# Moving the pair-product reduction from VectorE to accumulating TensorE transposes, with the product buffers doubled and the PSUM-to-featT copy split

A Trainium2 kernel in raw Bass, reviewed for correctness before it was run.

## The reference

~~~python
import numpy as np
import jax
import jax.numpy as jnp
def _softmax(x, axis=-1):
    return jax.nn.softmax(x, axis=axis)
def _gelu(x):
    return jax.nn.gelu(x, approximate=True)
def _silu(x):
    return jax.nn.silu(x)
def _sigmoid(x):
    return jax.nn.sigmoid(x)
def _layernorm(x, axis=-1, eps=1e-05):
    m = jnp.mean(x, axis=axis, keepdims=True)
    v = jnp.var(x, axis=axis, keepdims=True)
    return (x - m) / jnp.sqrt(v + eps)
def _scatter_add(tgt, idx, src, axis=0):
    return tgt.at[idx].add(src)
def _segment_sum(src, seg, n):
    return jax.ops.segment_sum(src, seg, n)
kernel_name = 'mk_dlrm_tower_d1_rec_r8_5a7e67'
def setup_inputs(seed: int=0):
    np.random.seed(seed)
    _w = jnp.asarray
    def _rec_inputs():
        import jax
        import jax.numpy as jnp
        _tk = jax.random.key(seed)
        dense_ctx = jax.random.normal(jax.random.fold_in(_tk, 190), (2048, 16), jnp.float32)
        ids = jnp.stack([jax.random.randint(jax.random.fold_in(_tk, 200 + f), (2048,), 0, v, jnp.int32) for f, v in enumerate([1000, 12500, 125000, 1000, 1000, 1000, 1000, 1000, 1250, 125000, 1250, 1250, 12500, 125000, 1250, 125000, 125000, 1000, 1000, 12500, 1250, 1250, 1000, 1250, 12500, 12500, 1000, 1250, 12500, 12500, 125000, 1000])], axis=1)
        tbl_0 = 0.05 * jax.random.normal(jax.random.fold_in(_tk, 500 + 0), (1000, 16), jnp.float32)
        tbl_1 = 0.05 * jax.random.normal(jax.random.fold_in(_tk, 500 + 1), (12500, 16), jnp.float32)
        tbl_2 = 0.05 * jax.random.normal(jax.random.fold_in(_tk, 500 + 2), (125000, 16), jnp.float32)
        tbl_3 = 0.05 * jax.random.normal(jax.random.fold_in(_tk, 500 + 3), (1000, 16), jnp.float32)
        tbl_4 = 0.05 * jax.random.normal(jax.random.fold_in(_tk, 500 + 4), (1000, 16), jnp.float32)
        tbl_5 = 0.05 * jax.random.normal(jax.random.fold_in(_tk, 500 + 5), (1000, 16), jnp.float32)
        tbl_6 = 0.05 * jax.random.normal(jax.random.fold_in(_tk, 500 + 6), (1000, 16), jnp.float32)
        tbl_7 = 0.05 * jax.random.normal(jax.random.fold_in(_tk, 500 + 7), (1000, 16), jnp.float32)
        tbl_8 = 0.05 * jax.random.normal(jax.random.fold_in(_tk, 500 + 8), (1250, 16), jnp.float32)
        tbl_9 = 0.05 * jax.random.normal(jax.random.fold_in(_tk, 500 + 9), (125000, 16), jnp.float32)
        tbl_10 = 0.05 * jax.random.normal(jax.random.fold_in(_tk, 500 + 10), (1250, 16), jnp.float32)
        tbl_11 = 0.05 * jax.random.normal(jax.random.fold_in(_tk, 500 + 11), (1250, 16), jnp.float32)
        tbl_12 = 0.05 * jax.random.normal(jax.random.fold_in(_tk, 500 + 12), (12500, 16), jnp.float32)
        tbl_13 = 0.05 * jax.random.normal(jax.random.fold_in(_tk, 500 + 13), (125000, 16), jnp.float32)
        tbl_14 = 0.05 * jax.random.normal(jax.random.fold_in(_tk, 500 + 14), (1250, 16), jnp.float32)
        tbl_15 = 0.05 * jax.random.normal(jax.random.fold_in(_tk, 500 + 15), (125000, 16), jnp.float32)
        tbl_16 = 0.05 * jax.random.normal(jax.random.fold_in(_tk, 500 + 16), (125000, 16), jnp.float32)
        tbl_17 = 0.05 * jax.random.normal(jax.random.fold_in(_tk, 500 + 17), (1000, 16), jnp.float32)
        tbl_18 = 0.05 * jax.random.normal(jax.random.fold_in(_tk, 500 + 18), (1000, 16), jnp.float32)
        tbl_19 = 0.05 * jax.random.normal(jax.random.fold_in(_tk, 500 + 19), (12500, 16), jnp.float32)
        tbl_20 = 0.05 * jax.random.normal(jax.random.fold_in(_tk, 500 + 20), (1250, 16), jnp.float32)
        tbl_21 = 0.05 * jax.random.normal(jax.random.fold_in(_tk, 500 + 21), (1250, 16), jnp.float32)
        tbl_22 = 0.05 * jax.random.normal(jax.random.fold_in(_tk, 500 + 22), (1000, 16), jnp.float32)
        tbl_23 = 0.05 * jax.random.normal(jax.random.fold_in(_tk, 500 + 23), (1250, 16), jnp.float32)
        tbl_24 = 0.05 * jax.random.normal(jax.random.fold_in(_tk, 500 + 24), (12500, 16), jnp.float32)
        tbl_25 = 0.05 * jax.random.normal(jax.random.fold_in(_tk, 500 + 25), (12500, 16), jnp.float32)
        tbl_26 = 0.05 * jax.random.normal(jax.random.fold_in(_tk, 500 + 26), (1000, 16), jnp.float32)
        tbl_27 = 0.05 * jax.random.normal(jax.random.fold_in(_tk, 500 + 27), (1250, 16), jnp.float32)
        tbl_28 = 0.05 * jax.random.normal(jax.random.fold_in(_tk, 500 + 28), (12500, 16), jnp.float32)
        tbl_29 = 0.05 * jax.random.normal(jax.random.fold_in(_tk, 500 + 29), (12500, 16), jnp.float32)
        tbl_30 = 0.05 * jax.random.normal(jax.random.fold_in(_tk, 500 + 30), (125000, 16), jnp.float32)
        tbl_31 = 0.05 * jax.random.normal(jax.random.fold_in(_tk, 500 + 31), (1000, 16), jnp.float32)
        _rk = jax.random.fold_in(_tk, 7)
        W_top1 = 0.0441942 * jax.random.normal(jax.random.fold_in(_tk, 801), (512, 512), jnp.float32)
        W_top2 = 0.0441942 * jax.random.normal(jax.random.fold_in(_tk, 802), (512, 256), jnp.float32)
        W_top3 = 0.0625 * jax.random.normal(jax.random.fold_in(_tk, 803), (256, 1), jnp.float32)
        b_top1 = jnp.zeros((512,), jnp.float32)
        b_top2 = jnp.zeros((256,), jnp.float32)
        return (dense_ctx, ids, tbl_0, tbl_1, tbl_2, tbl_3, tbl_4, tbl_5, tbl_6, tbl_7, tbl_8, tbl_9, tbl_10, tbl_11, tbl_12, tbl_13, tbl_14, tbl_15, tbl_16, tbl_17, tbl_18, tbl_19, tbl_20, tbl_21, tbl_22, tbl_23, tbl_24, tbl_25, tbl_26, tbl_27, tbl_28, tbl_29, tbl_30, tbl_31, W_top1, b_top1, W_top2, b_top2, W_top3)
    dense_ctx, ids, tbl_0, tbl_1, tbl_2, tbl_3, tbl_4, tbl_5, tbl_6, tbl_7, tbl_8, tbl_9, tbl_10, tbl_11, tbl_12, tbl_13, tbl_14, tbl_15, tbl_16, tbl_17, tbl_18, tbl_19, tbl_20, tbl_21, tbl_22, tbl_23, tbl_24, tbl_25, tbl_26, tbl_27, tbl_28, tbl_29, tbl_30, tbl_31, W_top1, b_top1, W_top2, b_top2, W_top3 = _rec_inputs()
    def _L0_rec_setup():
        import jax, jax.numpy as jnp
        import numpy as np
        def _pair_indices(num_fields: int):
            row, col = ([], [])
            for i in range(num_fields - 1):
                for j in range(i + 1, num_fields):
                    row.append(i)
                    col.append(j)
            return (np.asarray(row, dtype=np.int32), np.asarray(col, dtype=np.int32))
        key = jax.random.key(seed)
        B, F, D = (2048, 32, 16)
        x = jax.random.normal(key, (B, F, D), dtype=jnp.float32)
        return {'x': x}
    _L0_rec_all = _L0_rec_setup()
    _L0_rec_in = {k: v for k, v in _L0_rec_all.items() if k in ()}
    del _L0_rec_all
    return {'dense_ctx': dense_ctx, 'ids': ids, 'tbl_0': tbl_0, 'tbl_1': tbl_1, 'tbl_2': tbl_2, 'tbl_3': tbl_3, 'tbl_4': tbl_4, 'tbl_5': tbl_5, 'tbl_6': tbl_6, 'tbl_7': tbl_7, 'tbl_8': tbl_8, 'tbl_9': tbl_9, 'tbl_10': tbl_10, 'tbl_11': tbl_11, 'tbl_12': tbl_12, 'tbl_13': tbl_13, 'tbl_14': tbl_14, 'tbl_15': tbl_15, 'tbl_16': tbl_16, 'tbl_17': tbl_17, 'tbl_18': tbl_18, 'tbl_19': tbl_19, 'tbl_20': tbl_20, 'tbl_21': tbl_21, 'tbl_22': tbl_22, 'tbl_23': tbl_23, 'tbl_24': tbl_24, 'tbl_25': tbl_25, 'tbl_26': tbl_26, 'tbl_27': tbl_27, 'tbl_28': tbl_28, 'tbl_29': tbl_29, 'tbl_30': tbl_30, 'tbl_31': tbl_31, 'W_top1': W_top1, 'b_top1': b_top1, 'W_top2': W_top2, 'b_top2': b_top2, 'W_top3': W_top3}
def reference(dense_ctx, ids, tbl_0, tbl_1, tbl_2, tbl_3, tbl_4, tbl_5, tbl_6, tbl_7, tbl_8, tbl_9, tbl_10, tbl_11, tbl_12, tbl_13, tbl_14, tbl_15, tbl_16, tbl_17, tbl_18, tbl_19, tbl_20, tbl_21, tbl_22, tbl_23, tbl_24, tbl_25, tbl_26, tbl_27, tbl_28, tbl_29, tbl_30, tbl_31, W_top1, b_top1, W_top2, b_top2, W_top3):
    import jax
    import jax.numpy as jnp
    def _L0_rec_ref(x):
        import jax, jax.numpy as jnp
        import numpy as np
        def _pair_indices(num_fields: int):
            row, col = ([], [])
            for i in range(num_fields - 1):
                for j in range(i + 1, num_fields):
                    row.append(i)
                    col.append(j)
            return (np.asarray(row, dtype=np.int32), np.asarray(col, dtype=np.int32))
        num_fields = x.shape[1]
        row, col = _pair_indices(num_fields)
        return jnp.sum(x[:, row, :] * x[:, col, :], axis=2)
    e = jnp.stack([tbl_0[ids[:, 0]], tbl_1[ids[:, 1]], tbl_2[ids[:, 2]], tbl_3[ids[:, 3]], tbl_4[ids[:, 4]], tbl_5[ids[:, 5]], tbl_6[ids[:, 6]], tbl_7[ids[:, 7]], tbl_8[ids[:, 8]], tbl_9[ids[:, 9]], tbl_10[ids[:, 10]], tbl_11[ids[:, 11]], tbl_12[ids[:, 12]], tbl_13[ids[:, 13]], tbl_14[ids[:, 14]], tbl_15[ids[:, 15]], tbl_16[ids[:, 16]], tbl_17[ids[:, 17]], tbl_18[ids[:, 18]], tbl_19[ids[:, 19]], tbl_20[ids[:, 20]], tbl_21[ids[:, 21]], tbl_22[ids[:, 22]], tbl_23[ids[:, 23]], tbl_24[ids[:, 24]], tbl_25[ids[:, 25]], tbl_26[ids[:, 26]], tbl_27[ids[:, 27]], tbl_28[ids[:, 28]], tbl_29[ids[:, 29]], tbl_30[ids[:, 30]], tbl_31[ids[:, 31]]], axis=1)
    z = _L0_rec_ref(e)
    z = z.reshape(z.shape[0], -1)
    h = jnp.concatenate([z, dense_ctx], axis=1)
    h = jnp.maximum(h @ W_top1 + b_top1, 0.0)
    h = jnp.maximum(h @ W_top2 + b_top2, 0.0)
    y = h @ W_top3
    return y
_drawn_inputs = setup_inputs
def setup_inputs(seed=0):
    import zlib
    import numpy as np
    out = dict(_drawn_inputs(seed))
    spreads = {'b_top1': (0.0, 0.1), 'b_top2': (0.0, 0.1)}
    factors = {'tbl_0': 4.938,
     'tbl_1': 4.823,
     'tbl_2': 4.627,
     'tbl_3': 4.486,
     'tbl_4': 3.969,
     'tbl_5': 5.084,
     'tbl_6': 4.379,
     'tbl_7': 4.032,
     'tbl_8': 4.652,
     'tbl_9': 4.4,
     'tbl_10': 4.424,
     'tbl_11': 4.3,
     'tbl_12': 4.211,
     'tbl_13': 4.053,
     'tbl_14': 4.747,
     'tbl_15': 4.431,
     'tbl_16': 4.121,
     'tbl_17': 4.773,
     'tbl_18': 4.191,
     'tbl_19': 4.4,
     'tbl_20': 4.221,
     'tbl_21': 4.446,
     'tbl_22': 4.568,
     'tbl_23': 4.702,
     'tbl_24': 4.664,
     'tbl_25': 4.218,
     'tbl_26': 4.504,
     'tbl_27': 4.493,
     'tbl_28': 4.703,
     'tbl_29': 4.443,
     'tbl_30': 4.5,
     'tbl_31': 4.818}
    for name, (base, spread) in spreads.items():
        noise = np.random.default_rng([zlib.crc32(name.encode()), seed]).standard_normal(out[name].shape)
        drawn = base * np.exp(spread * noise) if base else spread * noise
        out[name] = jnp.asarray(drawn.astype(out[name].dtype))
    for name, factor in factors.items():
        out[name] = (out[name] * factor).astype(out[name].dtype)
    return out
~~~

## The kernel before

This version passed the check below.

~~~python
def shifted_pairs(fields):
    pairs = []
    for k in range(1, fields // 2 + 1):
        for i in range(fields if 2 * k < fields else fields // 2):
            j = (i + k) % fields
            pairs.append((min(i, j), max(i, j)))
    return pairs
def build(nc, dense, ids, tables, w1, b1, w2, b2, w3, identity, out):
    import concourse.bass as bass
    from concourse import mybir
    from contextlib import ExitStack
    fp32, i32 = mybir.dt.float32, mybir.dt.int32
    ALU, ACT, AX = mybir.AluOpType, mybir.ActivationFunctionType, mybir.AxisListType
    P = 128
    B, F = ids.shape
    D = tables[0].shape[1]
    DENSE = dense.shape[1]
    H1, H2 = w2.shape
    NPAIR = F * (F - 1) // 2
    K1 = NPAIR + DENSE
    TILES = B // P
    GT = 4
    GROUPS = TILES // GT
    GB = GT * P
    KT1, KT2, KT3 = K1 // P, H1 // P, H2 // P
    SHIFTS = F // 2
    HALF = SHIFTS // 2
    WRAP = SHIFTS
    ROW = F * D
    ids_t = ids.rearrange("(u s p) f -> u s p f", p=P, s=2)
    dense_t = dense.rearrange("(u s p) f -> u s p f", p=P, s=2)
    ctx = ExitStack()
    with ctx:
        def sb(name, shape, dt=fp32):
            return ctx.enter_context(nc.sbuf_tensor(name, shape, dt))
        def pb(name, shape):
            return ctx.enter_context(nc.psum_tensor(name, shape, fp32))
        def sem(name):
            return ctx.enter_context(nc.semaphore(name))
        w1_sb = sb("w1_sb", [P, KT1, H1])
        w2_sb = sb("w2_sb", [P, KT2, H2])
        w3_sb = sb("w3_sb", [P, KT3])
        b1_sb = sb("b1_sb", [P, KT2])
        b2_sb = sb("b2_sb", [P, KT3])
        ident = sb("ident", [P, P])
        idx = [sb(f"idx{s}", [P, F], i32) for s in range(2)]
        emb = [sb(f"emb{s}", [P, (F + WRAP) * D]) for s in range(2)]
        prod = [sb(f"prod{s}", [P, HALF * ROW]) for s in range(2)]
        feat = [sb(f"feat{s}", [P, K1]) for s in range(2)]
        featT = sb("featT", [P, KT1, GB])
        h1 = sb("h1", [P, KT2, GB])
        h2 = sb("h2", [P, KT3, GB])
        y = sb("y", [1, B])
        ps_t = pb("ps_t", [P, KT1, P])
        ps_1 = [pb(f"ps_1{n}", [P, GB]) for n in range(KT2)]
        ps_2 = [pb(f"ps_2{n}", [P, GB]) for n in range(KT3)]
        ps_y = pb("ps_y", [P, GB])
        weights_in = sem("weights_in")
        idx_in = [sem(f"idx_in{s}") for s in range(2)]
        dense_in = [sem(f"dense_in{s}") for s in range(2)]
        gathered = [sem(f"gathered{s}") for s in range(2)]
        tiles_started = sem("tiles_started")
        wrapped = sem("wrapped")
        emb_slots = sem("emb_slots")
        feat_slots = sem("feat_slots")
        mult_a = sem("mult_a")
        mult_b = sem("mult_b")
        pairs_a = sem("pairs_a")
        pairs_b = sem("pairs_b")
        transposed = sem("transposed")
        featT_ready = sem("featT_ready")
        layer1 = sem("layer1")
        h1_ready = sem("h1_ready")
        layer2 = sem("layer2")
        h2_ready = sem("h2_ready")
        layer3 = sem("layer3")
        y_ready = sem("y_ready")
        stored = sem("stored")
        block = ctx.enter_context(nc.Block())
        @block.sync
        def _(sp):
            sp.sem_inc(feat_slots, 2)
            for tile_pair in range(1):
                for s in range(2):
                    sp.dma_start(idx[s][:, :], ids_t[0, s, :, :]).then_inc(idx_in[s], 16)
                    sp.dma_start(feat[s][:, NPAIR:K1], dense_t[0, s, :, :]).then_inc(dense_in[s], 16)
            sp.dma_start(ident[:, :], identity).then_inc(weights_in, 16)
            sp.dma_start(w1_sb[:, :, :], w1.rearrange("(k p) n -> p k n", p=P)).then_inc(weights_in, 16)
            sp.dma_start(w2_sb[:, :, :], w2.rearrange("(k p) n -> p k n", p=P)).then_inc(weights_in, 16)
            sp.dma_start(w3_sb[:, :], w3).then_inc(weights_in, 16)
            sp.dma_start(b1_sb[:, :], b1).then_inc(weights_in, 16)
            sp.dma_start(b2_sb[:, :], b2).then_inc(weights_in, 16)
            with sp.Fori(1, TILES // 2) as u:
                for s in range(2):
                    sp.wait_ge(gathered[s], u * (16 * F))
                    sp.dma_start(idx[s][:, :], ids_t[u, s, :, :]).then_inc(idx_in[s], 16)
                    sp.wait_ge(feat_slots, u * 2 + (s + 1))
                    sp.dma_start(feat[s][:, NPAIR:K1], dense_t[u, s, :, :]).then_inc(dense_in[s], 16)
            sp.wait_ge(y_ready, GROUPS)
            sp.dma_start(out.rearrange("b o -> o b"), y[0:1, :]).then_inc(stored, 16)
            sp.wait_ge(stored, 16)
        @block.gpsimd
        def _(pool):
            pool.sem_inc(emb_slots, 2)
            with pool.Fori(0, TILES, 2) as t:
                for s in range(2):
                    pool.wait_ge(idx_in[s], t * 8 + 16)
                    pool.wait_ge(emb_slots, t + (s + 1))
                    pool.sem_inc(tiles_started, 1)
                    for f in range(F):
                        nc.gpsimd.indirect_dma_start(
                            out=emb[s][:, f * D:(f + 1) * D], out_offset=None, in_=tables[f],
                            in_offset=bass.IndirectOffsetOnAxis(ap=idx[s][:, f:f + 1], axis=0),
                        ).then_inc(gathered[s], 16)
        def window(t, s, first, step, count, size):
            a = t[s][:, :]
            return bass.AP(a.tensor, a.offset + first, [list(a.ap[0]), [step, count], [1, size]])
        @block.vector
        def _(dve):
            with dve.Fori(0, TILES, 2) as t:
                for s in range(2):
                    e = emb[s]
                    dve.wait_ge(wrapped, t + (s + 1))
                    dve.wait_ge(gathered[s], t * (8 * F) + 16 * F)
                    nc.vector.tensor_tensor(
                        prod[0][:, :].rearrange("p (k r) -> p k r", k=HALF),
                        window(emb, s, 0, 0, HALF, ROW), window(emb, s, D, D, HALF, ROW), ALU.mult).then_inc(mult_a, 1)
                    nc.vector.tensor_tensor(
                        prod[1][:, 0:(HALF - 1) * ROW].rearrange("p (k r) -> p k r", k=HALF - 1),
                        window(emb, s, 0, 0, HALF - 1, ROW),
                        window(emb, s, (HALF + 1) * D, D, HALF - 1, ROW), ALU.mult).then_inc(mult_b, 1)
                    last = nc.vector.tensor_tensor(
                        prod[1][:, (HALF - 1) * ROW:(HALF - 1) * ROW + ROW // 2],
                        e[:, 0:ROW // 2], e[:, ROW // 2:ROW], ALU.mult)
                    last.then_inc(mult_b, 1)
                    dve.wait_ge(feat_slots, t + (s + 1))
                    dve.wait_ge(mult_a, t + (s + 1))
                    nc.vector.tensor_reduce(
                        feat[s][:, 0:HALF * F], prod[0][:, :].rearrange("p (q d) -> p q d", d=D),
                        AX.X, ALU.add).then_inc(pairs_a, 1)
                    dve.wait_ge(mult_b, t * 2 + (2 * s + 2))
                    nc.vector.tensor_reduce(
                        feat[s][:, HALF * F:NPAIR],
                        prod[1][:, 0:(NPAIR - HALF * F) * D].rearrange("p (q d) -> p q d", d=D),
                        AX.X, ALU.add).then_inc(pairs_b, 1)
                    dve.wait_ge(pairs_a, t + (s + 1))
                    dve.wait_ge(pairs_b, t + (s + 1))
                    dve.sem_inc(emb_slots, 1)
        @block.tensor
        def _(pe):
            pe.wait_ge(weights_in, 6 * 16)
            with pe.Fori(0, GROUPS) as g:
                for q in range(GT):
                    s = q % 2
                    pe.wait_ge(pairs_a, g * GT + (q + 1))
                    pe.wait_ge(pairs_b, g * GT + (q + 1))
                    pe.wait_ge(dense_in[s], g * (GT * 8) + 16 * (q // 2 + 1))
                    if q:
                        pe.wait_ge(featT_ready, g * GT + q)
                    for k in range(KT1):
                        last = nc.tensor.transpose(ps_t[:, k, :], feat[s][:, k * P:(k + 1) * P], ident[:, :])
                    last.then_inc(transposed, 1)
                pe.wait_ge(featT_ready, g * GT + GT)
                for n in range(KT2):
                    for k in range(KT1):
                        last = nc.tensor.matmul(ps_1[n][:, :], w1_sb[:, k, n * P:(n + 1) * P], featT[:, k, :],
                                                start=(k == 0), stop=(k == KT1 - 1))
                    last.then_inc(layer1, 1)
                for n in range(KT3):
                    if n == 0:
                        pe.wait_ge(h1_ready, g * KT2 + KT2)
                    for k in range(KT2):
                        last = nc.tensor.matmul(ps_2[n][:, :], w2_sb[:, k, n * P:(n + 1) * P], h1[:, k, :],
                                                start=(k == 0), stop=(k == KT2 - 1))
                    last.then_inc(layer2, 1)
                pe.wait_ge(h2_ready, g * KT3 + KT3)
                for k in range(KT3):
                    last = nc.tensor.matmul(ps_y[0:1, :], w3_sb[:, k:k + 1], h2[:, k, :],
                                            start=(k == 0), stop=(k == KT3 - 1))
                last.then_inc(layer3, 1)
                pe.wait_ge(y_ready, g + 1)
        @block.scalar
        def _(act):
            with act.Fori(0, GROUPS) as g:
                for q in range(GT):
                    s = q % 2
                    act.wait_ge(gathered[s], g * (GT * 8 * F) + 16 * F * (q // 2 + 1))
                    nc.scalar.copy(emb[s][:, ROW:ROW + WRAP * D], emb[s][:, 0:WRAP * D]).then_inc(wrapped, 1)
                    act.wait_ge(transposed, g * GT + (q + 1))
                    act.sem_inc(feat_slots, 1)
                    nc.scalar.copy(featT[:, :, q * P:(q + 1) * P], ps_t[:, :, :]).then_inc(featT_ready, 1)
                for n in range(KT2):
                    act.wait_ge(layer1, g * KT2 + (n + 1))
                    nc.scalar.activation(h1[:, n, :], ps_1[n][:, :], ACT.Relu, bias=b1_sb[:, n:n + 1]).then_inc(h1_ready, 1)
                for n in range(KT3):
                    act.wait_ge(layer2, g * KT3 + (n + 1))
                    nc.scalar.activation(h2[:, n, :], ps_2[n][:, :], ACT.Relu, bias=b2_sb[:, n:n + 1]).then_inc(h2_ready, 1)
                act.wait_ge(layer3, g + 1)
                nc.scalar.copy(y[0:1, bass.ts(g, GB)], ps_y[0:1, :]).then_inc(y_ready, 1)
def kernel(**inputs):
    import numpy as np
    import concourse.bacc as bacc
    from concourse import mybir
    from concourse.bass_utils import run_bass_kernel_spmd as run
    F = inputs["ids"].shape[1]
    pairs = shifted_pairs(F)
    row_of = {}
    for i in range(F - 1):
        for j in range(i + 1, F):
            row_of[i, j] = len(row_of)
    w1 = np.asarray(inputs["W_top1"])
    order = [row_of[p] for p in pairs] + list(range(len(pairs), w1.shape[0]))
    b1, b2, w3 = (np.asarray(inputs[k]) for k in ("b_top1", "b_top2", "W_top3"))
    host = {
        "dense": np.asarray(inputs["dense_ctx"]),
        "ids": np.asarray(inputs["ids"]),
        "w1": np.ascontiguousarray(w1[order]),
        "b1": np.ascontiguousarray(b1.reshape(-1, 128).T),
        "w2": np.asarray(inputs["W_top2"]),
        "b2": np.ascontiguousarray(b2.reshape(-1, 128).T),
        "w3": np.ascontiguousarray(w3.reshape(-1, 128).T),
        "identity": np.eye(128, dtype=np.float32),
    }
    for f in range(F):
        host[f"tbl_{f}"] = np.asarray(inputs[f"tbl_{f}"])
    nc = bacc.Bacc("TRN2", target_bir_lowering=False, num_devices=1)
    ap = {k: nc.dram_tensor(f"in_{k}", v.shape, mybir.dt.from_np(v.dtype), kind="ExternalInput").ap()
          for k, v in host.items()}
    B = host["ids"].shape[0]
    out = nc.dram_tensor("out_y", (B, 1), mybir.dt.float32, kind="ExternalOutput").ap()
    build(nc, ap["dense"], ap["ids"], [ap[f"tbl_{f}"] for f in range(F)],
          ap["w1"], ap["b1"], ap["w2"], ap["b2"], ap["w3"], ap["identity"], out)
    r = run(nc, [{f"in_{k}": v for k, v in host.items()}], core_ids=[0])
    return r.results[0]["out_y"]
~~~

## The change

The change removes the two VectorE `tensor_reduce` instructions from each tile. The sum over the 16 embedding columns is instead taken in PSUM: for each block of pairs, sixteen strided slices of the product buffer are transposed into the same `ps_t` region, with `start` on the first and accumulation on the rest. The product buffers are doubled per tile slot. ScalarE then copies the summed, already transposed features into `featT` for the first layer.

~~~diff
--- before.py
+++ after.py
@@ -44,9 +44,9 @@
         b2_sb = sb("b2_sb", [P, KT3])
         ident = sb("ident", [P, P])
         idx = [sb(f"idx{s}", [P, F], i32) for s in range(2)]
         emb = [sb(f"emb{s}", [P, (F + WRAP) * D]) for s in range(2)]
-        prod = [sb(f"prod{s}", [P, HALF * ROW]) for s in range(2)]
+        prod = [[sb(f"prod{s}{h}", [P, HALF * ROW]) for h in range(2)] for s in range(2)]
         feat = [sb(f"feat{s}", [P, K1]) for s in range(2)]
         featT = sb("featT", [P, KT1, GB])
         h1 = sb("h1", [P, KT2, GB])
         h2 = sb("h2", [P, KT3, GB])
@@ -121,45 +121,39 @@
                 for s in range(2):
                     e = emb[s]
                     dve.wait_ge(wrapped, t + (s + 1))
                     dve.wait_ge(gathered[s], t * (8 * F) + 16 * F)
+                    dve.wait_ge(feat_slots, t + (s + 1))
                     nc.vector.tensor_tensor(
-                        prod[0][:, :].rearrange("p (k r) -> p k r", k=HALF),
+                        prod[s][0][:, :].rearrange("p (k r) -> p k r", k=HALF),
                         window(emb, s, 0, 0, HALF, ROW), window(emb, s, D, D, HALF, ROW), ALU.mult).then_inc(mult_a, 1)
                     nc.vector.tensor_tensor(
-                        prod[1][:, 0:(HALF - 1) * ROW].rearrange("p (k r) -> p k r", k=HALF - 1),
+                        prod[s][1][:, 0:(HALF - 1) * ROW].rearrange("p (k r) -> p k r", k=HALF - 1),
                         window(emb, s, 0, 0, HALF - 1, ROW),
                         window(emb, s, (HALF + 1) * D, D, HALF - 1, ROW), ALU.mult).then_inc(mult_b, 1)
                     last = nc.vector.tensor_tensor(
-                        prod[1][:, (HALF - 1) * ROW:(HALF - 1) * ROW + ROW // 2],
+                        prod[s][1][:, (HALF - 1) * ROW:(HALF - 1) * ROW + ROW // 2],
                         e[:, 0:ROW // 2], e[:, ROW // 2:ROW], ALU.mult)
                     last.then_inc(mult_b, 1)
-                    dve.wait_ge(feat_slots, t + (s + 1))
                     dve.wait_ge(mult_a, t + (s + 1))
-                    nc.vector.tensor_reduce(
-                        feat[s][:, 0:HALF * F], prod[0][:, :].rearrange("p (q d) -> p q d", d=D),
-                        AX.X, ALU.add).then_inc(pairs_a, 1)
                     dve.wait_ge(mult_b, t * 2 + (2 * s + 2))
-                    nc.vector.tensor_reduce(
-                        feat[s][:, HALF * F:NPAIR],
-                        prod[1][:, 0:(NPAIR - HALF * F) * D].rearrange("p (q d) -> p q d", d=D),
-                        AX.X, ALU.add).then_inc(pairs_b, 1)
-                    dve.wait_ge(pairs_a, t + (s + 1))
-                    dve.wait_ge(pairs_b, t + (s + 1))
                     dve.sem_inc(emb_slots, 1)
         @block.tensor
         def _(pe):
             pe.wait_ge(weights_in, 6 * 16)
             with pe.Fori(0, GROUPS) as g:
                 for q in range(GT):
                     s = q % 2
-                    pe.wait_ge(pairs_a, g * GT + (q + 1))
-                    pe.wait_ge(pairs_b, g * GT + (q + 1))
+                    pe.wait_ge(mult_a, g * GT + (q + 1))
+                    pe.wait_ge(mult_b, g * (2*GT) + (2*q + 2))
                     pe.wait_ge(dense_in[s], g * (GT * 8) + 16 * (q // 2 + 1))
                     if q:
                         pe.wait_ge(featT_ready, g * GT + q)
                     for k in range(KT1):
-                        last = nc.tensor.transpose(ps_t[:, k, :], feat[s][:, k * P:(k + 1) * P], ident[:, :])
+                        cols = P if k < KT1 - 1 else P - DENSE
+                        src = prod[s][k // 2][:, (k % 2) * P * D:((k % 2) * P + cols) * D].rearrange("p (q d) -> p d q", d=D)
+                        for d in range(D):
+                            last = nc.tensor.matmul(ps_t[0:cols, k, :], src[:, d, :], ident[:, :], is_transpose=True, start=(d == 0), stop=(d == D - 1))
                     last.then_inc(transposed, 1)
                 pe.wait_ge(featT_ready, g * GT + GT)
                 for n in range(KT2):
                     for k in range(KT1):
@@ -187,9 +181,10 @@
                     act.wait_ge(gathered[s], g * (GT * 8 * F) + 16 * F * (q // 2 + 1))
                     nc.scalar.copy(emb[s][:, ROW:ROW + WRAP * D], emb[s][:, 0:WRAP * D]).then_inc(wrapped, 1)
                     act.wait_ge(transposed, g * GT + (q + 1))
                     act.sem_inc(feat_slots, 1)
-                    nc.scalar.copy(featT[:, :, q * P:(q + 1) * P], ps_t[:, :, :]).then_inc(featT_ready, 1)
+                    nc.scalar.copy(featT[:, 0:KT1 - 1, q * P:(q + 1) * P], ps_t[:, 0:KT1 - 1, :])
+                    nc.scalar.copy(featT[0:P - DENSE, KT1 - 1, q * P:(q + 1) * P], ps_t[0:P - DENSE, KT1 - 1, :]).then_inc(featT_ready, 1)
                 for n in range(KT2):
                     act.wait_ge(layer1, g * KT2 + (n + 1))
                     nc.scalar.activation(h1[:, n, :], ps_1[n][:, :], ACT.Relu, bias=b1_sb[:, n:n + 1]).then_inc(h1_ready, 1)
                 for n in range(KT3):
~~~

## The check

The check is the build for the chip, then a run in the instruction-level simulator with its race detector on. The run must end, and the outputs must be finite and agree with the reference within bounds. The ways it can end:

A. it passes
B. a data race: two accesses to the same memory (SBUF, PSUM or DRAM) that nothing orders, a PSUM bank conflict among them
C. a semaphore race: a wait that different increments can meet, or an increment or clear that is not ordered with a wait and can change what the wait sees
D. deadlock or hang: instructions wait on each other for ever, whether the build finds the cycle, the simulator stops, or the run times out
E. NaN or inf turns up in an output or on the way
F. wrong values: finite, but they differ from the reference by more than the check allows
G. a read of memory that was never written or still holds another tile's data, or an access out of bounds
H. the build refuses the kernel: no space, an operand or instruction that the hardware rules do not allow, or a check of the builder such as low-precision accumulation
I. the chip stops the program with an error

## The review, before the run

Sizes: F=32, D=16, NPAIR=496, K1=512, KT1=4, GT=4, GROUPS=4, ROW=512, HALF=8.

**Least trusted: the dense rows of `featT`.** Before, the last block of `feat` held 112 pairs and 16 dense columns. The full 128-column transpose and full copy carried both into `featT[:, 3, :]`.

Now `cols = P if k < KT1 - 1 else P - DENSE` gives 112 for k=3, and the source is `prod`, which holds no dense data. ScalarE writes `featT[:, 0:KT1 - 1, ...]` and `featT[0:P - DENSE, KT1 - 1, ...]`, which is partitions 0 to 111 of block 3.

SP still loads dense into `feat[s][:, NPAIR:K1]`, and PE still waits on `dense_in`, but no instruction reads `feat` any more. Nothing in the kernel writes `featT[112:128, 3, :]`.

Layer 1 is unchanged: `nc.tensor.matmul(ps_1[n][:, :], w1_sb[:, k, n * P:(n + 1) * P], featT[:, k, :], ...)`. At k=3 it contracts over all 128 partitions, 16 of them never written. The simulator holds NaN there. In group 0, n=0, every element of `ps_1[0]` takes a NaN term; Relu, layer 2 and layer 3 carry it to `y`. Even with finite leftover bytes, the dense features would be missing from the result.

**`prod` reuse.** DVE writes `prod[s]` for tile T after `dve.wait_ge(feat_slots, t + (s + 1))`. The semaphore starts at 2 and ScalarE adds one after each `transposed` wait. T+1 therefore means that tiles up to T-2 are transposed, which covers the last reader of that slot. Safe.

**PE reads of `prod`.** `mult_a` gains 1 per tile and `mult_b` gains 2. The waits `g * GT + (q + 1)` and `g * (2*GT) + (2*q + 2)` match on every trip. Safe.

**`emb` reuse.** `emb_slots` is raised after DVE waits for `mult_a` and both `mult_b` increments, so all reads have completed. ScalarE's wrap copy precedes them through `wrapped`. Safe.

**`ps_t` reuse.** PE waits on `featT_ready` before the next tile's transposes. The first ScalarE copy has no increment of its own; the second carries it. ScalarE is a strict FIFO, so the later completion should cover the earlier one. A detector that wants an increment on each instruction would report a race here, a smaller doubt.

**`feat` DMA.** It still writes the dense columns, ordered through `dense_in`, PE, `transposed` and `feat_slots`. Safe, but useless.

**Deadlock.** Moving the `feat_slots` wait before the multiplies needs only tile T-2 transposed, which does not depend on tile T. No cycle.

**Indices.** Block k uses `prod[s][k // 2]` at offset `(k % 2) * 2048`. Block 3 ends at 3840, exactly what DVE writes (7*512 + 256). The pair order matches the reordered `w1`.

**Accumulating transposes.** `ps_t` is one bank. Each k clears the bits with `start` at d=0, then adds fifteen slices. The k groups run one after another, so a later clear does not harm finished data. The Trainium skill's PSUM page says that transposes of 1- or 2-byte elements never accumulate, and that an fp32 transpose sets the written bits. These operands are fp32, so the sum is plausible, but it rests on the simulator treating `is_transpose=True` with `start=False` as an add. If it overwrites, only the d=15 product survives.

**Space.** `prod` now takes 64 KiB per partition, and the total is about 115 KiB of roughly 208 KiB. PSUM is 1+4+2+1 = 8 banks. Fits.

The missing writer is certain. The remaining uncertainty is whether the check reports it as NaN or as an unwritten read; since the simulator fills rather than refuses such memory, NaN is likelier.

Chances: A 2, B 6, C 1, D 1, E 48, F 6, G 31, H 4, I 1.
Forecast: E

## The result

The version read memory that it had not written, or went out of bounds.

~~~text
RuntimeError: Attempt to read data for sbuf tensor featT (id: 22) accessed memory that's partially uninitialized
~~~

## The repair

A later version passed the same check. Against the failing version:

~~~diff
--- before.py
+++ after.py
@@ -14,7 +14,7 @@
     P = 128
     B, F = ids.shape
     D = tables[0].shape[1]
-    DENSE = dense.shape[1]
+    DENSE = dense.shape[0]
     H1, H2 = w2.shape
     NPAIR = F * (F - 1) // 2
     K1 = NPAIR + DENSE
@@ -28,7 +28,7 @@
     WRAP = SHIFTS
     ROW = F * D
     ids_t = ids.rearrange("(u s p) f -> u s p f", p=P, s=2)
-    dense_t = dense.rearrange("(u s p) f -> u s p f", p=P, s=2)
+    dense_T = dense
     ctx = ExitStack()
     with ctx:
         def sb(name, shape, dt=fp32):
@@ -47,7 +47,7 @@
         emb = [sb(f"emb{s}", [P, (F + WRAP) * D]) for s in range(2)]
         prod = [[sb(f"prod{s}{h}", [P, HALF * ROW]) for h in range(2)] for s in range(2)]
         feat = [sb(f"feat{s}", [P, K1]) for s in range(2)]
-        featT = sb("featT", [P, KT1, GB])
+        featT = sb("featT", [P, KT1, B])
         h1 = sb("h1", [P, KT2, GB])
         h2 = sb("h2", [P, KT3, GB])
         y = sb("y", [1, B])
@@ -83,7 +83,7 @@
             for tile_pair in range(1):
                 for s in range(2):
                     sp.dma_start(idx[s][:, :], ids_t[0, s, :, :]).then_inc(idx_in[s], 16)
-                    sp.dma_start(feat[s][:, NPAIR:K1], dense_t[0, s, :, :]).then_inc(dense_in[s], 16)
+            sp.dma_start(featT[P - DENSE:P, KT1 - 1, :], dense_T).then_inc(weights_in, 16)
             sp.dma_start(ident[:, :], identity).then_inc(weights_in, 16)
             sp.dma_start(w1_sb[:, :, :], w1.rearrange("(k p) n -> p k n", p=P)).then_inc(weights_in, 16)
             sp.dma_start(w2_sb[:, :, :], w2.rearrange("(k p) n -> p k n", p=P)).then_inc(weights_in, 16)
@@ -95,7 +95,6 @@
                     sp.wait_ge(gathered[s], u * (16 * F))
                     sp.dma_start(idx[s][:, :], ids_t[u, s, :, :]).then_inc(idx_in[s], 16)
                     sp.wait_ge(feat_slots, u * 2 + (s + 1))
-                    sp.dma_start(feat[s][:, NPAIR:K1], dense_t[u, s, :, :]).then_inc(dense_in[s], 16)
             sp.wait_ge(y_ready, GROUPS)
             sp.dma_start(out.rearrange("b o -> o b"), y[0:1, :]).then_inc(stored, 16)
             sp.wait_ge(stored, 16)
@@ -139,13 +138,12 @@
                     dve.sem_inc(emb_slots, 1)
         @block.tensor
         def _(pe):
-            pe.wait_ge(weights_in, 6 * 16)
+            pe.wait_ge(weights_in, 7 * 16)
             with pe.Fori(0, GROUPS) as g:
                 for q in range(GT):
                     s = q % 2
                     pe.wait_ge(mult_a, g * GT + (q + 1))
                     pe.wait_ge(mult_b, g * (2*GT) + (2*q + 2))
-                    pe.wait_ge(dense_in[s], g * (GT * 8) + 16 * (q // 2 + 1))
                     if q:
                         pe.wait_ge(featT_ready, g * GT + q)
                     for k in range(KT1):
@@ -157,7 +155,7 @@
                 pe.wait_ge(featT_ready, g * GT + GT)
                 for n in range(KT2):
                     for k in range(KT1):
-                        last = nc.tensor.matmul(ps_1[n][:, :], w1_sb[:, k, n * P:(n + 1) * P], featT[:, k, :],
+                        last = nc.tensor.matmul(ps_1[n][:, :], w1_sb[:, k, n * P:(n + 1) * P], featT[:, k, bass.ts(g, GB)],
                                                 start=(k == 0), stop=(k == KT1 - 1))
                     last.then_inc(layer1, 1)
                 for n in range(KT3):
@@ -182,8 +180,8 @@
                     nc.scalar.copy(emb[s][:, ROW:ROW + WRAP * D], emb[s][:, 0:WRAP * D]).then_inc(wrapped, 1)
                     act.wait_ge(transposed, g * GT + (q + 1))
                     act.sem_inc(feat_slots, 1)
-                    nc.scalar.copy(featT[:, 0:KT1 - 1, q * P:(q + 1) * P], ps_t[:, 0:KT1 - 1, :])
-                    nc.scalar.copy(featT[0:P - DENSE, KT1 - 1, q * P:(q + 1) * P], ps_t[0:P - DENSE, KT1 - 1, :]).then_inc(featT_ready, 1)
+                    nc.scalar.copy(featT[:, 0:KT1 - 1, :].rearrange("p k (g c) -> p k g c", c=GB)[:, :, g, q * P:(q + 1) * P], ps_t[:, 0:KT1 - 1, :])
+                    nc.scalar.copy(featT[0:P - DENSE, KT1 - 1, :].rearrange("p (g c) -> p g c", c=GB)[:, g, q * P:(q + 1) * P], ps_t[0:P - DENSE, KT1 - 1, :]).then_inc(featT_ready, 1)
                 for n in range(KT2):
                     act.wait_ge(layer1, g * KT2 + (n + 1))
                     nc.scalar.activation(h1[:, n, :], ps_1[n][:, :], ACT.Relu, bias=b1_sb[:, n:n + 1]).then_inc(h1_ready, 1)
@@ -207,7 +205,7 @@
     order = [row_of[p] for p in pairs] + list(range(len(pairs), w1.shape[0]))
     b1, b2, w3 = (np.asarray(inputs[k]) for k in ("b_top1", "b_top2", "W_top3"))
     host = {
-        "dense": np.asarray(inputs["dense_ctx"]),
+        "dense": np.ascontiguousarray(np.asarray(inputs["dense_ctx"]).T),
         "ids": np.asarray(inputs["ids"]),
         "w1": np.ascontiguousarray(w1[order]),
         "b1": np.ascontiguousarray(b1.reshape(-1, 128).T),
~~~

## Which parts matter

Each of these was run through the same check:

- only the part of the repair at lines 17 to 17 (from `DENSE = dense.shape[1]`) of the failing version: was refused by the build ("AssertionError: ran out of PSUM while allocating tensor ps_13 (dt.float32[128, 512]) /   line 226, in kernel: build(nc, ap["dense"], ap["ids"], [ap[f"tbl_{f}"] for f in range(F)], /   line 55, in build: ps_1 = [pb(f"ps_1{n}", [P, GB]) for n in range(KT2)]")
- only the part of the repair at lines 142 to 142 (from `pe.wait_ge(weights_in, 6 * 16)`) of the failing version: deadlocked ("DeadlockException: Deadlock detected! / simulate(): machine quiescent with 5 timeline(s) still parked — deadlock: /   core 0 I-220: parked on SemWait { wait: SyncWait { sync_type: semaphore, id: 102, ant_name: Some("idx_in1"), wait_mode: sem_ge_reg, wait_value: None, wait_reg: Some("Pool_tmp_115") }, receive_overhead_ns: 8 }")
- only the part of the repair at lines 148 to 160 (from `pe.wait_ge(dense_in[s], g * (GT * 8) + 16 * (q // 2 + 1))`) of the failing version: was refused by the build ("IndexError: For AP AP { tensor: Py(0x7fe739229620), offset: Int(0), ap: BoxedI64Pairs([[2048, 128], [512, 4], [1, 512]]), const_val: None, runtime_checks: RuntimeChecks(None), dep_tracking_offset: None }, index DynSlice(start=RuntimeValue(val=BinaryOp(left=RuntimeValue(val=RegisterHandles(handles=(RegisterHandle(name="PE_PE___fori_365_i_snap_368", engine=PE),)), min_val=0, max_val=3, guaranteed_mod_val=0, out_of_modulus=1), right=RuntimeValue(val=512, min_val=512, max_val=512, guaranteed_mod_val=0, out_of_modulus=512), op=mult), min_val=0, max_val=1536, ")
- only the part of the repair at lines 185 to 210 (from `nc.scalar.copy(featT[:, 0:KT1 - 1, q * P:(q + 1) * P], ps_t[:, 0:KT1 -`) of the failing version: was refused by the build ("ValueError: Cannot solve for u in group ["u", "s", "p"]. input_dims = [["u", "s", "p"], ["f"]], input_shape = [16, 2048], assignments = {"p": 128, "s": 2} /   line 226, in kernel: build(nc, ap["dense"], ap["ids"], [ap[f"tbl_{f}"] for f in range(F)], /   line 31, in build: dense_t = dense.rearrange("(u s p) f -> u s p f", p=P, s=2)")
- the repair without its part at lines 17 to 17 (from `DENSE = dense.shape[1]`) of the failing version: was refused by the build ("AssertionError: ran out of SBUF while allocating tensor featT (dt.float32[128, 19, 2048]); need 155648B, have 76928B (base=152416, top=229344) /   line 224, in kernel: build(nc, ap["dense"], ap["ids"], [ap[f"tbl_{f}"] for f in range(F)], /   line 50, in build: featT = sb("featT", [P, KT1, B])")
- the repair without its part at lines 142 to 142 (from `pe.wait_ge(weights_in, 6 * 16)`) of the failing version: failed with a semaphore race ("SemaphoreRace: PE (I-355) waits for semaphore $100 weights_in >= 96, which can be met by SP (I-55) (incremented it to 16), SP (I-56) (incremented it to 32), SP (I-57) (incremented it to 48), SP (I-58) (incremented it to 64), SP (I-59) (incremented it to 80), SP (I-60) (incremented it to 96) and also by SP (I-56) (incremented it to 32), SP (I-57) (incremented it to 48), SP (I-58) (incremented it to 64), SP (I-59) (incremented it to 80), SP (I-60) (incremented it to 96), SP (I-61) (incremented it to 112): on hardware the wait may pass after either.")

## Why

The fault is that sixteen partitions of `featT` lost their only writer, while the reader still takes all 128.

Before the change, `feat[s]` held 496 pair sums and 16 dense columns. The last transposed block therefore carried 112 pairs and 16 dense features, and `nc.scalar.copy(featT[:, :, q * P:(q + 1) * P], ps_t[:, :, :])` wrote all 128 partitions of all four blocks.

The change takes the transposes from `prod`, which holds no dense data. Block 3 shrinks through `cols = P if k < KT1 - 1 else P - DENSE`, which is 128 - 16 = 112. ScalarE then writes `featT[0:P - DENSE, KT1 - 1, q * P:(q + 1) * P]`, partitions 0 to 111. The dense DMA still targets `feat[s][:, NPAIR:K1]`, but nothing reads `feat` any more.

Layer 1 is the only reader of `featT`. PE reaches it after `pe.wait_ge(featT_ready, g * GT + GT)`, so in group 0 four tiles have filled the 512 columns. With n=0, blocks k=0, 1 and 2 are fully written. At k=3 the operand `featT[:, k, :]` spans 112 written partitions and 16 unwritten ones, which fits the message's "partially uninitialized". The message names the tensor but no instruction, so this place is derived from the code.

The repair supplies the missing writer: `sp.dma_start(featT[P - DENSE:P, KT1 - 1, :], dense_T).then_inc(weights_in, 16)`. It loads partitions 112 to 127 of block 3 from a dense input that the host has transposed. `featT` grows to `B` columns so that one load serves all groups. The matmul therefore reads `bass.ts(g, GB)`, and the two copies write group g's columns.

This is a cure and not a silencing, since the dense features now reach layer 1 and the outputs agree with the reference. Zeroing the 16 rows would probably quiet the read but would leave the dense term out (not run).

The runs show how the supporting lines hang together:

- `DENSE = dense.shape[0]` goes with the transposed input. If only one of the two is changed, DENSE becomes 2048, K1 2544 and KT1 19. Line 17 alone then runs out of PSUM: `ps_t` takes five banks, three of `ps_1` fit, and `ps_13` fails. The repair without line 17 runs out of SBUF at 19 * 2048 * 4 = 155648 bytes.
- `7 * 16` counts the added DMA. Without it there is a semaphore race, because any six of seven increments meet 96. Alone it deadlocks: the six DMAs in the sync block bring `weights_in` to 96, and PE's wait for 112 stands before its loop.
- The group of PE edits alone is refused, because `bass.ts(g, GB)` reaches past 512 columns. The group with the copies and the host transpose alone is refused by the old `dense_t` rearrange.

No group tried alone cures the fault, and the new DMA was not run by itself. Dropping the `feat` loads and the `dense_in` wait belongs together, since without the loads nothing raises `dense_in`. The loaded data was dead, and the loads as written cannot stay with the transposed input, as the refused `dense_t` rearrange shows. The `feat` buffer itself stays allocated and unused.

The evidence does not settle whether a smaller repair would pass, such as keeping `featT` at `GB` columns and loading the dense rows per group (not run).

## On a chip

It would do harm on a chip: layer 1 would multiply the last 16 rows of `w1` by whatever bytes lie in those partitions, and the dense features would be missing from the result whatever the bytes are. This rests on the code; no run on a chip is shown.

## The review in hindsight

The review named the cause exactly: "Nothing in the kernel writes `featT[112:128, 3, :]`", against a matmul that contracts over 128 partitions. The step that decided it was listing who writes and who reads each part of `featT` after the copy was split.

It then chose another letter, E, with 31 on G. The step that went wrong was "since the simulator fills rather than refuses such memory, NaN is likelier". That took the NaN fill to mean that the read itself goes unreported. By the review's own order of events the unwritten operand is read before any NaN can reach `ps_1[0]` or `y`, so a check on reads speaks first.

Two smaller doubts are closed by the repair as far as this check goes. The first ScalarE copy still has no increment, and the accumulating fp32 transposes are unchanged, yet that version passes. No run shown tells whether a chip adds an fp32 transpose in the same way.

## What to carry to other kernels

When a change replaces the source of a transpose or copy, list everything the old source carried, side columns included, and find a new writer for each. When a write is narrowed, compare its partition range with every later read of the same buffer: here 112 were written and 128 read. If a cause is an unwritten operand, expect this simulator to be able to stop at the read, before any NaN reaches an output.
